# A change to a kernel

A Trainium2 kernel in raw Bass. Each change is traced through the code before it is run; then its result is given, and at the end why.

## The inputs

From the reference program:

~~~python
kernel_name = 'mk_macaron_d2_jaxref_r8_6e0142'
~~~

The reference program's inputs, by name, type and shape:

~~~text
L0_attn_x: float32 [8, 256, 128]
L0_attn_ln_gamma: float32 [128]
L0_attn_ln_beta: float32 [128]
L0_attn_w_qkv: float32 [128, 3072]
L0_attn_w_out: float32 [1024, 128]
L0_attn_b_out: float32 [128]
L0_ffn_ew: float32 [6, 3]
L0_ffn_act_w: float32 [6]
L0_ffn_We: float32 [20, 128, 128]
L0_ffn_be: float32 [20, 128]
L0_ffn_Wq: float32 [6, 128, 128]
L0_ffn_Wk: float32 [6, 128, 128]
L0_ffn_Wv: float32 [6, 128, 128]
L0_ffn_Wo: float32 [6, 128, 128]
L0_ffn_ln_g: float32 [128]
L0_ffn_ln_b: float32 [128]
L1_attn_in_proj_w: float32 [512, 128]
L1_attn_conv1d_w: float32 [256, 1, 4]
L1_attn_conv1d_bias: float32 [256]
L1_attn_x_proj_w: float32 [96, 256]
L1_attn_dt_proj_w: float32 [256, 64]
L1_attn_dt_proj_b: float32 [256]
L1_attn_A_log: float32 [256, 16]
L1_attn_D: float32 [256]
L1_attn_conv1db_w: float32 [256, 1, 4]
L1_attn_conv1db_bias: float32 [256]
L1_attn_x_projb_w: float32 [96, 256]
L1_attn_dt_projb_w: float32 [256, 64]
L1_attn_dt_projb_b: float32 [256]
L1_attn_A_b_log: float32 [256, 16]
L1_attn_D_b: float32 [256]
L1_attn_out_proj_w: float32 [128, 256]
L1_attn_fft_conv_w: float32 [512, 512, 5]
L1_attn_fft_conv_b: float32 [512]
L1_ffn_gate_w: float32 [128, 8]
L1_ffn_w1: float32 [8, 128, 64]
L1_ffn_w2: float32 [8, 64, 128]
L1_ffn_w3: float32 [8, 128, 64]
~~~

## The kernel

This version passes the check below. Parts that the changes do not touch are left out, as marked.

~~~python
from contextlib import ExitStack
import numpy as np
import concourse.bass as bass
from concourse import mybir
F32 = mybir.dt.float32
ALU = mybir.AluOpType
ACT = mybir.ActivationFunctionType
AX = mybir.AxisListType
P = 128
D = 128
B, N = 8, 256
TOK = B * N
TT = TOK // P
NODES = 6
HEADS, DH = 8, 16
SLOT = 32
GROUP = P // SLOT
NG = HEADS // GROUP
# ... lines 19 to 26 left out
class Kernel:
    def __init__(self, nc, d, ctx):
        self.nc, self.d, self.ctx, self.sems = nc, d, ctx, {}
        self.x = self.sb("x", [P, TT, D])
        self.xT = self.sb("xT", [P, TOK])
        self.ident = self.sb("ident", [P, P])
        self.eps = self.sb("eps", [P, 1])
        self.eps6 = self.sb("eps6", [P, 1])
        self.eps2 = self.sb("eps2", [P, 1])
# ... lines 36 to 45 stand in the diff
    def sem(self, name, ctx):
        if id(ctx) not in self.sems:
# ... lines 48 to 51 left out
class Front:
    def __init__(self, k, tag, ctx, banks, y, twice=False, affine=None):
# ... lines 54 to 61 left out
    def root(self):
        k = self.k
        k.nc.scalar.activation(k.sd[:, :], k.mv[:, :, 1], ACT.Sqrt, scale=self.scale, bias=self.eps[:, :]).then_inc(self.sd_sb, 1)
# ... lines 65 to 69 left out
    def center(self, dve, b):
        k = self.k
        if b >= self.bufs:
            dve.wait_ge(self.tp_ps, b - self.bufs + 1)
        for t in (2 * b, 2 * b + 1):
            last = k.nc.vector.tensor_scalar(self.y[:, b % self.bufs, t % 2, :], k.x[:, t, :], k.mv[:, t, 0:1],
                                             k.rs[:, t:t + 1], ALU.subtract, ALU.mult)
        last.then_inc(self.y_sb, 1)
    def turn(self, pe, b):
        k = self.k
        pe.wait_ge(self.y_sb, b + 1)
        for i in range(2):
            last = k.nc.tensor.transpose(self.banks[b // 2][:, (b % 2) * N + i * P:(b % 2) * N + (i + 1) * P], self.y[:, b % self.bufs, i, :], k.ident[:, :])
        last.then_inc(self.tp_ps, 1)
    def evacuate(self, act, pair):
# ... lines 85 to 88 left out
            k.nc.scalar.activation(dst, self.banks[pair], ACT.Identity, scale=self.affine[0], bias=self.affine[1])\
                .then_inc(self.xT_sb, 1)
# ... lines 91 to 96 stand in the diff
class FfnWeights:
    def __init__(self, k, ctx):
# ... lines 99 to 103 left out
        self.bq = k.sb("ffn_bq", [P, NODES], ctx)
        self.bk = k.sb("ffn_bk", [P, NODES], ctx)
# ... lines 106 to 111 stand in the diff
        wn = k.sb("prep_wn", [P, NODES, 8, D], ctx)
        vec = k.sb("prep_vec", [P, 7 * NODES], ctx)
        be = vec[:, 0:3 * NODES].rearrange("p (a c) -> p a c", a=3)
# ... lines 115 to 130 left out
        vec_loaded = k.sem("prep_vec_loaded", ctx)
        stats_sb = k.sem("prep_stats_sb", ctx)
        stats = k.sb("prep_stats", [P, TT, 6], ctx)
        block = ctx.enter_context(nc.Block())
        @block.sync
        def _(sp):
            for c in range(NODES):
                sp.dma_start(wn[:, c, :, :], d["wn"][:, c, :, :]).then_inc(loaded[c], 16)
                if c == 0:
                    sp.dma_start(k.x[:, :, :], d["x"]).then_inc(x_loaded, 16)
                    sp.dma_start(vec[:, :], d["vec"]).then_inc(vec_loaded, 16)
                    sp.dma_start(k.ident[:, :], d["ident"]).then_inc(vec_loaded, 16)
                    sp.dma_start(w.hot[:, :], d["hot"]).then_inc(vec_loaded, 16)
        @block.tensor
        def _(pe):
            for c in range(NODES):
                pe.wait_ge(loaded[c], 16)
                for i in range(3):
                    last = nc.tensor.matmul(ps[:, c, i * D:(i + 1) * D], wn[:, c, i, :], wn[:, c, 3 + i, :], start=True, stop=True)
                last.then_inc(products, 1)
                if c == 0:
                    pe.wait_ge(vec_loaded, 48)
                for i in range(3):
                    last = nc.tensor.matmul(ps[:, 6, 4 * c + i:4 * c + i + 1], wn[:, c, 3 + i, :], be[:, i, c:c + 1], start=True, stop=True)
            last.then_inc(biases, 1)
            pe.wait_ge(bv_sb, 1)
# ... lines 157 to 162 stand in the diff
            nc.vector.memset(k.eps6[:, :], FFN_EPS)
            nc.vector.memset(k.eps2[:, :], LN_EPS * LN_EPS)
            dve.wait_ge(x_loaded, 16)
            for t in range(TT):
                nc.vector.bn_stats(stats[:, t, :], k.x[:, t, :]).then_inc(stats_sb, 1)
            for t in range(TT):
                dve.wait_ge(stats_sb, t + 1)
                nc.vector.bn_aggr(k.mv[:, t, :], stats[:, t, :])
            dve.wait_ge(vec_loaded, 48)
            nc.vector.tensor_scalar(ewq[:, :], ew[:, 0, :], float(DH) ** -0.5, None, ALU.mult).then_inc(scaled, 1)
            nc.vector.tensor_copy(w.identb[:, :], k.ident[:, :])
            dve.wait_ge(scaled, 1)
            for c in range(NODES):
                dve.wait_ge(loaded[c], 16)
                dve.wait_ge(products, c + 1)
                nc.vector.tensor_scalar(w.wq[:, c, :], ps[:, c, 0:D], ewq[:, c:c + 1], None, ALU.mult)
                nc.vector.tensor_scalar(w.wk[:, c, :], ps[:, c, D:2 * D], ew[:, 1, c:c + 1], None, ALU.mult)
                nc.vector.tensor_scalar(w.wv[:, c, :], ps[:, c, 2 * D:3 * D], ew[:, 2, c:c + 1], None, ALU.mult)
                nc.vector.tensor_scalar(w.we[:, c, :], wn[:, c, 7, :], ew[:, 0, c:c + 1], None, ALU.mult)
                nc.vector.tensor_scalar(w.wo[:, c, :], wn[:, c, 6, :], aw[:, c:c + 1], None, ALU.mult)
            dve.wait_ge(biases, 1)
            pb = ps[:, 6, 0:4 * NODES].rearrange("p (c e) -> p c e", e=4)
            nc.vector.tensor_tensor(bv[:, :], pb[:, :, 2], ew[:, 2, :], ALU.mult).then_inc(bv_sb, 1)
            nc.vector.tensor_tensor(w.bq[:, :], pb[:, :, 0], ewq[:, :], ALU.mult)
            nc.vector.tensor_tensor(w.bk[:, :], pb[:, :, 1], ew[:, 1, :], ALU.mult)
            nc.vector.tensor_tensor(beq[:, :], be[:, 0, :], ew[:, 0, :], ALU.mult).then_inc(chain, 1)
            dve.wait_ge(bvo_ps, 1)
            nc.vector.tensor_tensor(bvo[:, :], ps[:, 7, 0:NODES], aw[:, :], ALU.mult).then_inc(chain, 1)
            dve.wait_ge(chain, 2)
            nc.vector.tensor_tensor(w.bo[:, :], bvo[:, :], beq[:, :], ALU.add)
# ... lines 193 to 199 stand in the diff
        self.c, self.b = divmod(n, B)
        self.two = n % 2
def ffn_item(step, lag):
    return Item(step - lag) if 0 <= step - lag < ITEMS else None
def ffn_phase(k, w, tag, following=None):
    nc, d = k.nc, k.d
    with ExitStack() as ctx:
        nodes = [k.xT] + [k.sb(f"{tag}_node{c}", [P, TOK], ctx) for c in range(NODES)]
# ... lines 208 to 214 stand in the diff
        nmx = k.sb(f"{tag}_nmx", [P, 2, HEADS], ctx)
        mr = k.sb(f"{tag}_mr", [P, 2, HEADS], ctx)
        mp = k.sb(f"{tag}_mp", [P, 2, 3, HEADS], ctx, BF16)
# ... lines 218 to 224 left out
        ty = k.sb(f"{tag}_ty", [P, B, 2, D], ctx)
        st6 = k.sb(f"{tag}_st6", [P, B, 2, 6], ctx)
        mv6 = k.sb(f"{tag}_mv6", [P, B, 2, 2], ctx)
        sd6 = k.sb(f"{tag}_sd6", [P, B, 2], ctx)
        rs6 = k.sb(f"{tag}_rs6", [P, B, 2], ctx)
        stx = k.sb(f"{tag}_stx", [P, 2, 2, 6], ctx)
        ny = k.sb(f"{tag}_ny", [P, 4, 2, D], ctx)
        s_bank = [k.psum(f"{tag}_s{i}", [P, GROUP // 2, N], ctx) for i in range(2)]
        t_bank = [k.psum(f"{tag}_t{i}", [P, GROUP, N], ctx) for i in range(2)]
# ... lines 234 to 240 stand in the diff
        s = {n: k.sem(f"{tag}_{n}", ctx) for n in names}
        graph = ExitStack()
        block = graph.enter_context(nc.Block())
        steps = range(ITEMS + TAIL_LAG)
        front = Front(k, tag, ctx, [t_bank[i // 2][:, i % 2 * 2:i % 2 * 2 + 2, :].rearrange("p a n -> p (a n)") for i in range(B // 2)], ny)
# ... lines 246 to 249 left out
        def ending(step, lag):
            n = step - lag - (ITEMS - B)
            return n if 0 <= n < B else None
        def tokens(t, item):
            return t[:, item.b * N:(item.b + 1) * N]
        @block.sync
        def _(sp):
            sp.dma_start(gb[:, :, :], d["ln_gb"].partition_broadcast(P)).then_inc(s["gb_in"], 16)
            for step in steps:
                f = ffn_item(step, 1)
                if f:
                    out = scr[f.two]
                    sp.wait_ge(s["lo_sb"], f.n + 1)
                    if f.n >= 2:
                        sp.wait_ge(s["stack0"], 16 * len(RUNS) * (f.n - 1))
                        sp.wait_ge(s["stack1"], 16 * len(RUNS) * (f.n - 1))
                    sp.dma_start(out.rearrange("t p n -> p t n"), parts[:, f.two, :, :]).then_inc(s["scr_in"], 16)
                    sp.wait_ge(s["scr_in"], 16 * (f.n + 1))
                    for g in range(NG):
                        if f.n >= STACKS:
                            sp.wait_ge(s["st_ps"], 4 * (f.n - STACKS) + 2 * g + 2)
                        row = 0
                        for n in RUNS:
                            src = bass.AP(out.tensor, g * GROUP * N,
                                          [[HEADS * N, n * DH], [(6 - n) * P * N, 2], [N, GROUP], [1, N]])
                            sp.dma_start(stack[row:row + n * DH, f.n % STACKS, :, g * GROUP:(g + 1) * GROUP, :], src)\
                                .then_inc(s[f"stack{g}"], 16)
                            row += n * DH
            if following:
                sp.wait_ge(s["m_in"], 16 * ITEMS)
                for t, n in following.loads:
                    sp.dma_start(t[tuple([slice(None)] * len(t.shape))], d[n]).then_inc(following.loaded, 16)
                sp.dma_start(following.bo[:, :], d["b_out"].partition_broadcast(P)).then_inc(following.loaded, 16)
        @block.tensor
        def _(pe):
            def scores(a, j):
                g, half, pair = j // 4, j // 2 % 2, j % 2
                if j % 4 == 0:
                    pe.wait_ge(s[f"stack{g}"], 16 * len(RUNS) * (a.n + 1))
# ... lines 289 to 292 left out
                for h in range(2):
                    last = nc.tensor.matmul(s_bank[j % 2][:, h, :],
                                            stack[0:ROWS, a.n % STACKS, 0, g * GROUP + pair * 2 + h, half * P:(half + 1) * P],
                                            stack[0:ROWS, a.n % STACKS, 1, g * GROUP + pair * 2 + h, :], start=True, stop=True)
                last.then_inc(s["s_ps"], 1)
            def scores_t(e, i):
# ... lines 299 to 306 stand in the diff
                    pe.wait_ge(s["pt_sb"], e.n * 4 + i - 1)
                for h in range(GROUP):
                    last = nc.tensor.matmul(t_bank[i % 2][:, h, :],
                                            stack[:, e.n % STACKS, 1, g * GROUP + h, half * P:(half + 1) * P],
                                            stack[:, e.n % STACKS, 0, g * GROUP + h, :], start=True, stop=True)
                last.then_inc(s["st_ps"], 1)
            def queries(f):
                if f.c:
                    pe.wait_ge(s["node_sb"], f.n - B + 1)
# ... lines 316 to 319 left out
                elif f.n:
                    pe.wait_ge(s["qf_sb"], f.n)
# ... lines 322 to 325 left out
                last.then_inc(s["qk_ps"], 1)
# ... lines 327 to 347 left out
            def context(u):
                e, m = (Item(x) if x < ITEMS else None for x in (u.n + 1, u.n + 2))
# ... lines 350 to 356 left out
                for g in range(NG):
                    for half in range(2):
                        for h in range(GROUP):
                            last = nc.tensor.matmul(act_bank[h * SLOT:(h + 1) * SLOT, g * N:(g + 1) * N],
                                                    v[:, u.two, half, h * NG + g, :],
                                                    pt[:, u.two, g, half, h, :], start=half == 0, stop=half == 1,
                                                    tile_position=(0, h * SLOT))
                last.then_inc(s["ctx_ps"], 1)
            def output(o):
                f = Item(o.n + OUT_LAG) if o.n + OUT_LAG < ITEMS else None
                if f:
                    pe.wait_ge(s["qf_sb"], f.n + 1)
# ... lines 369 to 372 left out
            def tail(r):
                pe.wait_ge(s["node_sb"], ITEMS - B + r + 1)
                pe.wait_ge(s["mx_sb"], 8 * min(ITEMS, ITEMS - B + r + TAIL_LAG - SCORE_LAG))
                if r:
                    pe.wait_ge(s["ty_sb"], r)
                for half in range(2):
                    last = nc.tensor.transpose(s_bank[1][:, half, 0:P],
                                               nodes[NODES][:, r * N + half * P:r * N + (half + 1) * P], k.ident[:, :])
# ... lines 381 to 442 left out
        @block.scalar
        def _(act):
            def exponent(e, i):
                g, half = divmod(i, 2)
                act.wait_ge(s["st_ps"], e.n * 4 + i + 1)
                if e.n >= 2 and i == 0:
# ... lines 449 to 454 stand in the diff
                u, o = ffn_item(step, SUM_LAG), ffn_item(step, OUT_LAG)
                if u:
                    exponent(u, 3)
                if e:
                    exponent(e, 0)
# ... lines 460 to 466 stand in the diff
                    last.then_inc(s["qf_sb"], 1)
                r = ending(step, TAIL_LAG)
                if r in rooted:
                    n = len(rooted[r])
                    act.wait_ge(s["mv6_sb"], r + 1)
                    nc.scalar.activation(sd6[:, r + 1 - n:r + 1, :], mv6[:, r + 1 - n:r + 1, :, 1], ACT.Sqrt, bias=k.eps6[:, :])\
                        .then_inc(s["sd6_sb"], n)
                if m:
# ... lines 475 to 479 left out
                    nc.scalar.activation(mrow[:, m.two, :], mrow_ps, ACT.Copy).then_inc(s["mrow_sb"], 1)
                if e:
# ... lines 482 to 484 left out
                    else:
                        act.wait_ge(s["v_zero"], 2)
                    nc.scalar.activation(v[:, e.two, :, :, 0:DH],
                                         act_bank[:, 0:N].rearrange("p (a h e) -> p a h e", a=2, h=HEADS),
                                         ACT.Copy).then_inc(s["v_sb"], 1)
                if m:
# ... lines 491 to 498 stand in the diff
                if e:
# ... lines 500 to 511 left out
        @block.vector
        def _(dve):
            def row_max(a, j):
# ... lines 515 to 519 left out
                nc.vector.tensor_reduce(mx[:, a.two, half, head:head + 2], s_bank[j % 2][:, :, :], AX.X, ALU.max)\
# ... lines 521 to 534 left out
            def center(r):
                dve.wait_ge(s["tok_ps"], r + 1)
                for half in range(2):
                    nc.vector.bn_stats(st6[:, r, half, :], s_bank[1][:, half, 0:P]).then_inc(s["st6_sb"], 1)
                for half in range(2):
                    dve.wait_ge(s["st6_sb"], 2 * r + half + 1)
                    last = nc.vector.bn_aggr(mv6[:, r, half, :], st6[:, r, half, :])
                last.then_inc(s["mv6_sb"], 1)
                dve.wait_ge(s["mv6_sb"], r + 1)
                dve.wait_ge(s["gb_sb"], 1)
                for half in range(2):
                    last = nc.vector.scalar_tensor_tensor(ty[:, r, half, :], s_bank[1][:, half, 0:P], mv6[:, r, half, 0:1],
                                                          gb[:, 0, :], ALU.subtract, ALU.mult)
                last.then_inc(s["ty_sb"], 1)
            def add(r):
# ... lines 550 to 554 left out
                for t in (2 * r, 2 * r + 1):
                    nc.vector.scalar_tensor_tensor(k.x[:, t, :], ty[:, r, t % 2, :], rs6[:, r, t % 2:t % 2 + 1], k.x[:, t, :],
                                                   ALU.mult, ALU.add).then_inc(s["x_sb"], 1)
                for t in (2 * r, 2 * r + 1):
                    dve.wait_ge(s["x_sb"], t + 1)
                    nc.vector.bn_stats(stx[:, r % 2, t % 2, :], k.x[:, t, :]).then_inc(s["stx_sb"], 1)
# ... lines 561 to 576 stand in the diff
                if draining(step):
                    if o:
                        by_token(o)
                        invert(o)
                    if r is not None:
                        center(r)
# ... lines 583 to 587 left out
                if r is not None:
                    center(r)
                if o:
                    by_token(o)
                for j in range(8):
                    if a:
                        row_max(a, j)
                    if o and j == 0:
# ... lines 596 to 603 stand in the diff
        def _(pool):
            def negate(m):
# ... lines 606 to 608 left out
                nc.gpsimd.tensor_scalar(nmx[:, :, :], mx[:, m.two, :, :], -1.0, None, ALU.mult).then_inc(s["nmx_sb"], 1)
# ... lines 610 to 614 left out
                nc.gpsimd.tensor_tensor(mr[:, :, :], nmx[:, :, :], mp[:, :, 0, :], ALU.subtract).then_inc(s["mr_sb"], 1)
# ... lines 616 to 618 left out
                nc.gpsimd.tensor_tensor(mp[:, :, 2, :], mr[:, :, :], mp[:, :, 1, :], ALU.subtract).then_inc(s["mp_sb"], 1)
            def split(f):
                pool.wait_ge(s["qf_sb"], f.n + 1)
# ... lines 622 to 635 stand in the diff
                pool.wait_ge(s["rsum_sb"], o.n + 1)
                if o.n:
                    pool.wait_ge(s["cf_sb"], o.n)
                nc.gpsimd.tensor_tensor(cn[:, :, :, :].rearrange("p j g e -> p g j e"), ct[:, :, :, 0:DH],
                                        rsum[:, :, :].rearrange("p g (j o) -> p g j o", o=1).broadcast_to([P, NG, N // SLOT, DH]),
                                        ALU.mult).then_inc(s["cn_sb"], 1)
            nc.gpsimd.memset(v[:, :, :, :, SUMROW:SLOT], 0.0).then_inc(s["v_zero"], 1)
            pool.wait_ge(s["v_zero"], 1)
            nc.gpsimd.memset(v[:, :, :, :, SUMROW:SUMROW + 1], 1.0).then_inc(s["v_zero"], 1)
            for step in steps:
                f, m, o = ffn_item(step, 0), ffn_item(step, MAX_LAG), ffn_item(step, OUT_LAG)
                if m:
# ... lines 648 to 654 stand in the diff
                    nc.gpsimd.tensor_scalar(gb[:, :, :], gb[:, :, :], 0.5, None, ALU.mult).then_inc(s["gb_sb"], 1)
                    pool.wait_ge(s["gb_sb"], 1)
                if ITEMS - B <= step < ITEMS:
                    xs = k.x[:, 2 * (step - ITEMS + B):2 * (step - ITEMS + B) + 2, :]
                    nc.gpsimd.tensor_tensor(xs, xs, gb[:, 1:2, :].broadcast_to([P, 2, D]), ALU.add).then_inc(s["xb_sb"], 1)
        graph.close()
HA, DA = 16, 64
QUADS = HA // 4
HALF = DA // 2
UNITS_A = B * QUADS
SOFT_LAG, TURN_LAG, PROJ_LAG = 2, 3, 4
VBUFS = 4
class Unit:
    def __init__(self, n):
        self.n = n
        self.b, self.p = divmod(n, QUADS)
        self.two = n % 2
def attn_unit(step, lag):
    return Unit(step - lag) if 0 <= step - lag < UNITS_A else None
# ... lines 674 to 683 left out
def attn_phase(k, a):
    nc, d = k.nc, k.d
    wqk, wv, wo, rope, bo = a.wqk, a.wv, a.wo, a.rope, a.bo
    with ExitStack() as ctx:
# ... lines 688 to 693 left out
        rinv = k.sb("at_rinv", [P, 2, 8], ctx)
        pr = k.sb("at_pr", [P, 2, 8, N], ctx)
# ... lines 696 to 703 left out
        names = ["stx_sb", "bias", "proj_ps", "rope_sb", "rot_sb", "v_ps", "v_sb", "sc_ps", "mx_sb", "nmx_sb",
                 "pr_sb", "rinv_sb", "pn01_sb", "pn23_sb", "tp_ps", "pt_sb", "cx_ps", "cx_sb", "op_ps", "x_sb"]
        s = {n: k.sem(f"at_{n}", ctx) for n in names}
        block = ctx.enter_context(nc.Block())
        front = Front(k, "at", ctx, [tp[pair % 2][:, :, :].rearrange("p a n -> p (a n)") for pair in range(B // 2)], ny, twice=True,
                      affine=(a.gb[:, 0:1], a.gb[:, 1:2]))
        steps = range(UNITS_A + PROJ_LAG + 1)
# ... lines 711 to 713 left out
        @block.tensor
        def _(pe):
# ... lines 716 to 735 left out
            def scores(m):
# ... lines 737 to 739 left out
                for qh in range(2):
                    for half in range(2):
                        for h in range(4):
                            rows = slice(h * HALF, (h + 1) * HALF)
# ... lines 744 to 747 left out
            def turn(t, h):
                pe.wait_ge(s[("pn01_sb", "pn23_sb")[h // 2]], t.n + 1)
                if t.n or h >= 2:
                    pe.wait_ge(s["pt_sb"], 4 * t.n + h - 1)
                else:
                    pe.wait_ge(front.xT_sb, B // 2 - 1 + h)
# ... lines 754 to 773 left out
            def project_out(o):
                pe.wait_ge(s["cx_sb"], o.n + 1)
                for half in range(2):
                    for pair in range(2):
                        last = nc.tensor.matmul(vc[:, 0, half * P:(half + 1) * P], cx[:, o.two, pair, half * P:(half + 1) * P],
# ... lines 779 to 783 left out
            for step in steps:
# ... lines 785 to 809 left out
                if step == 2:
                    for b in range(4, B):
# ... lines 812 to 814 left out
        @block.vector
        def _(dve):
            def rotate(f, which):
# ... lines 818 to 820 left out
                for i in range(2):
                    last = nc.vector.tensor_tensor(turned[:, which, i, :, :], projected(f, which)[:, :, :],
                                                   rope[:, i:i + 1, :].broadcast_to([P, 2, N]), ALU.mult)
                last.then_inc(s["rope_sb"], 1)
            def row_max(m, h):
                if h == 0:
                    dve.wait_ge(s["sc_ps"], m.n + 1)
                nc.vector.tensor_reduce(mx[:, m.two, 2 * h:2 * h + 2], sc[h][:, :, :], AX.X, ALU.max).then_inc(s["mx_sb"], 1)
            def negate(m, pair):
                dve.wait_ge(s["mx_sb"], 4 * m.n + 2 * pair + 2)
                nc.vector.tensor_scalar(nmx[:, m.two, 4 * pair:4 * pair + 4], mx[:, m.two, 4 * pair:4 * pair + 4], -scale,
                                        None, ALU.mult).then_inc(s["nmx_sb"], 1)
            def invert(m, pair):
                dve.wait_ge(s["pr_sb"], 4 * m.n + 2 * pair + 2)
                nc.vector.reciprocal(rinv[:, m.two, 4 * pair:4 * pair + 4], rsum[:, m.two, 4 * pair:4 * pair + 4])\
                    .then_inc(s["rinv_sb"], 1)
            def normalize(m):
                dve.wait_ge(s["rinv_sb"], 2 * m.n + 1)
                for i in range(4):
# ... lines 840 to 845 stand in the diff
                    dve.wait_ge(s["x_sb"], o.n)
                if o.p == 0:
# ... lines 848 to 859 left out
            for b in range(2):
                front.center(dve, b)
            dve.wait_ge(a.loaded, 16 * (len(a.loads) + 1))
            for step in steps:
# ... lines 864 to 873 left out
                if m:
                    row_max(m, 3)
                    negate(m, 1)
# ... lines 877 to 882 stand in the diff
                    for b in range(2 * step + 2, 2 * step + 4):
                        front.center(dve, b)
# ... lines 885 to 887 left out
        @block.gpsimd
        def _(pool):
            def rotate(f, which):
                pool.wait_ge(s["rope_sb"], 2 * f.n + which + 1)
                if f.n >= 2:
                    pool.wait_ge(s["sc_ps"], f.n - 1)
                nc.gpsimd.tensor_tensor(rot[:, f.two, which, 0, :], turned[:, which, 0, 0, :], turned[:, which, 1, 1, :],
                                        ALU.subtract).then_inc(s["rot_sb"], 1)
                nc.gpsimd.tensor_tensor(rot[:, f.two, which, 1, :], turned[:, which, 0, 1, :], turned[:, which, 1, 0, :],
                                        ALU.add).then_inc(s["rot_sb"], 1)
            def normalize(m):
                pool.wait_ge(s["rinv_sb"], 2 * m.n + 2)
                for i in range(4, 8):
                    last = nc.gpsimd.tensor_scalar(pr[:, m.two, i, :], pr[:, m.two, i, :], rinv[:, m.two, i:i + 1],
                                                   None, ALU.mult)
                last.then_inc(s["pn23_sb"], 1)
            for step in steps:
# ... lines 905 to 911 stand in the diff
                if f and f.p == 1:
                    pool.wait_ge(front.y_sb, f.b + 1)
                    xs = k.x[:, 2 * f.b:2 * f.b + 2, :]
                    nc.gpsimd.tensor_tensor(xs, xs, bo[:, :].rearrange("p (o d) -> p o d", o=1).broadcast_to([P, 2, D]), ALU.add)\
                        .then_inc(s["bias"], 1)
        @block.scalar
        def _(act):
# ... lines 919 to 923 left out
            def context(o):
# ... lines 925 to 927 left out
                nc.scalar.activation(cx[:, o.two, :, :], vc[:, :, :], ACT.Copy).then_inc(s["cx_sb"], 1)
            def exponent(m, h):
# ... lines 930 to 932 left out
                for i in (2 * h, 2 * h + 1):
                    last = nc.scalar.activation(pr[:, m.two, i, :], sc[h][:, i % 2, :], ACT.Exp, scale=scale,
                                                bias=nmx[:, m.two, i:i + 1], accum_out=rsum[:, m.two, i:i + 1])
# ... lines 936 to 941 stand in the diff
                t, o = attn_unit(step, TURN_LAG), attn_unit(step, PROJ_LAG)
                if t:
# ... lines 944 to 960 left out
                if t:
                    context(t)
# ... lines 963 to 968 stand in the diff
def moe_phase(k, tag, following=None):
    nc, d = k.nc, k.d
    EH = EXPERTS * HID
    CH = EH // P
    with ExitStack() as ctx:
# ... lines 974 to 994 left out
        front = Front(k, tag, ctx, [t[:, :] for t in a1 + a3], ny)
        names = ["loaded", "stored", "stx_sb", "lg_ps", "mx_sb", "sub_sb", "exp_sb", "tot_sb", "inv_sb", "pr_sb", "best_sb", "two_sb",
                 "rest_sb", "gate_sb", "a_ps", "u_sb", "g_sb", "h_sb", "tp_ps", "hT_sb", "y_ps", "x_sb"]
        s = {n: k.sem(f"{tag}_{n}", ctx) for n in names}
        block = ctx.enter_context(nc.Block())
        loads = [(wg, "gate_w"), (w1, "w1"), (w3, "w3"), (w2, "w2")]
        parts = (slice(0, GATE_A), slice(GATE_A, TT))
# ... lines 1002 to 1005 left out
        @block.sync
        def _(sp):
            for t, n in loads:
                sp.dma_start(t[tuple([slice(None)] * len(t.shape))], d[n]).then_inc(s["loaded"], 16)
            if following:
                for t, n in following.loads:
                    sp.dma_start(t[tuple([slice(None)] * len(t.shape))], d[n]).then_inc(following.loaded, 16)
                sp.dma_start(following.wc[:, :, :, :], d["cvr"].partition_broadcast(P)).then_inc(following.loaded, 16)
            else:
                for g in range(TT // 4):
                    sp.wait_ge(s["x_sb"], 4 * g + 4)
                    sp.dma_start(d["out"][:, 4 * g:4 * g + 4, :], k.x[:, 4 * g:4 * g + 4, :]).then_inc(s["stored"], 16)
                sp.wait_ge(s["stored"], 16 * (TT // 4))
        @block.tensor
        def _(pe):
            def logits(g):
                for t in range(parts[g].start, parts[g].stop):
                    pe.wait_ge(front.xT_sb, t // 4 + 1)
                    last = nc.tensor.matmul(logits_ps[g][:, t, :], k.xT[:, t * P:(t + 1) * P], wg[:, :], start=True, stop=True)
                last.then_inc(s["lg_ps"], 1)
            def up(t):
                if t >= 2:
                    pe.wait_ge(s["u_sb"], t - 1)
                else:
                    pe.wait_ge(front.xT_sb, B // 2)
                nc.tensor.matmul(a1[t % 2][:, :], k.xT[:, t * P:(t + 1) * P], w1[:, :], start=True, stop=True)
                nc.tensor.matmul(a3[t % 2][:, :], k.xT[:, t * P:(t + 1) * P], w3[:, :], start=True, stop=True).then_inc(s["a_ps"], 1)
            def turn(t):
                pe.wait_ge(s["h_sb"], t + 1)
                if t >= 2:
                    pe.wait_ge(s["hT_sb"], t - 1)
                for c in range(CH):
                    last = nc.tensor.transpose(tp[t % 2][:, c, :], h[:, t % 2, c * P:(c + 1) * P], k.ident[:, :])
                last.then_inc(s["tp_ps"], 1)
            def down(t):
                pe.wait_ge(s["hT_sb"], t + 1)
                if t >= 2:
                    pe.wait_ge(s["x_sb"], t - 1)
                else:
                    pe.wait_ge(s["sub_sb"], 2)
                for c in range(CH):
                    last = nc.tensor.matmul(yp[t % 2][:, 0:D], hT[:, t % 2, c, :], w2[:, c, :], start=c == 0, stop=c == CH - 1)
                last.then_inc(s["y_ps"], 1)
            for b in range(B):
                front.turn(pe, b)
            pe.wait_ge(s["loaded"], 16 * len(loads))
            logits(0)
            for step in steps:
                f, t = tile(step, 0), tile(step, TURN_E)
                if t is not None:
                    turn(t)
                if f is not None:
                    up(f)
                if t is not None:
                    down(t)
                if step == 1:
                    logits(1)
        @block.gpsimd
        def _(pool):
            for t in range(TT):
                pool.wait_ge(s["g_sb"], t + 1)
                if t >= 2:
                    pool.wait_ge(s["tp_ps"], t - 1)
                nc.gpsimd.tensor_tensor(h[:, t % 2, :], u1[:, t % 2, :], u3[:, t % 2, :], ALU.mult).then_inc(s["h_sb"], 1)
        @block.scalar
        def _(act):
            def exponent(g):
                act.wait_ge(s["sub_sb"], g + 1)
                nc.scalar.activation(lg[:, parts[g], :], lg[:, parts[g], :], ACT.Exp).then_inc(s["exp_sb"], 1)
            front.root()
            for pair in range(B // 2):
                front.evacuate(act, pair)
            exponent(0)
            for step in steps:
                f, t = tile(step, 0), tile(step, TURN_E)
                if t is not None:
                    act.wait_ge(s["tp_ps"], t + 1)
                    if t >= 2:
                        act.wait_ge(s["y_ps"], t - 1)
                    nc.scalar.activation(hT[:, t % 2, :, :], tp[t % 2][:, :, :], ACT.Copy).then_inc(s["hT_sb"], 1)
                if f is not None:
                    act.wait_ge(s["u_sb"], f + 1)
                    nc.scalar.activation(u1[:, f % 2, :], u1[:, f % 2, :], ACT.Silu).then_inc(s["g_sb"], 1)
                if step == 1:
                    exponent(1)
        @block.vector
        def _(dve):
            def gates(g):
# ... lines 1094 to 1099 left out
                nc.vector.tensor_tensor(lg[:, own, :], logits_ps[g][:, own, :], wide(mx), ALU.subtract).then_inc(s["sub_sb"], 1)
# ... lines 1101 to 1105 left out
                nc.vector.tensor_tensor(lg[:, own, :], lg[:, own, :], wide(inv), ALU.mult).then_inc(s["pr_sb"], 1)
# ... lines 1107 to 1115 left out
                nc.vector.tensor_tensor(gate[:, own, :], lg[:, own, :], rest[:, own, :], ALU.subtract).then_inc(s["gate_sb"], 1)
# ... lines 1117 to 1190 left out
def mamba_phase(k, w):
# ... lines 1192 to 1196 left out
    with ExitStack() as ctx:
# ... lines 1198 to 1237 left out
        block = ctx.enter_context(nc.Block())
# ... lines 1239 to 1249 left out
        def _(pe):
# ... lines 1251 to 1342 left out
            def spread(m, un, which):
                r, g = divmod(un, SU)
                bank, name, read = ((b_bank, "b_ps", "dbu_sb"), (c_bank, "c_ps", "hc_sb"))[which]
                if un == 0 and m.b == 0:
                    pe.wait_ge(norm.xT_sb, B // 2)
# ... lines 1348 to 1438 left out
        def _(act):
# ... lines 1440 to 1464 left out
            def softplus(f, rs):
# ... lines 1466 to 1473 left out
                nc.scalar.activation(e[:, rs, :, :], e[:, rs, :, :], ACT.Exp, scale=-1.0).then_inc(s["exp_sb"], inc)
                if f.b == 0 and rs.start == 0:
                    nc.scalar.activation(an[:, :, :, :], an[:, :, :, :], ACT.Exp).then_inc(s["an_exp"], 1)
# ... lines 1477 to 1521 left out
            def step(f, m, o):
# ... lines 1523 to 1529 left out
                if o:
                    act.wait_ge(s["sq2_sb"], o.b + 1)
                    nc.scalar.activation(vv[:, :, :], vv[:, :, :], ACT.Sqrt).then_inc(s["v_sb"], 1)
                for slot in range(UNITS):
# ... lines 1534 to 1549 left out
                    if o and slot == 2:
                        act.wait_ge(s["mv_sb"], DC * (o.b + 1))
                        nc.scalar.activation(sd[:, :], mv[:, :, 1], ACT.Sqrt, bias=k.eps[:, :]).then_inc(s["sd_sb"], 1)
# ... lines 1553 to 1585 left out
        def _(dve):
# ... lines 1587 to 1601 left out
            def front(f, slot):
                if slot == 4 and f.b == 0:
                    dve.wait_ge(s["an_exp"], 1)
                    nc.vector.tensor_scalar(an[:, :, :, :], an[:, :, :, :], -1.0, None, ALU.mult).then_inc(s["consts"], 1)
# ... lines 1606 to 1608 left out
            def scan(m, un):
# ... lines 1610 to 1621 left out
                for c in range(DC):
                    flat = hb[:, c, :, :].rearrange("p i n -> p (i n)")
                    dve.wait_ge(s["dbu_sb"], DC * (n - 1) + c + 1)
                    nc.vector.tensor_tensor_scan(flat, da[:, un % 2, c, :, :].rearrange("p i n -> p (i n)"), flat, 0.0,
                                                 ALU.mult, ALU.add).then_inc(s["scan_sb"], 1)
                dve.wait_ge(s["c_ps"], n)
                for c in range(DC):
                    dve.wait_ge(s["scan_sb"], DC * (n - 1) + c + 1)
                    nc.vector.tensor_tensor(hb[:, c, :, :], hb[:, c, :, :], c_bank[:, :, :], ALU.mult).then_inc(s["hc_sb"], 1)
            def energy(o):
                dve.wait_ge(s["f_sb"], FREQ * (o.b + 1))
                nc.vector.scalar_tensor_tensor(vv[:, :, :], sq[:, :, 0:N], 1.0, sq[:, :, N:2 * N], ALU.mult, ALU.add).then_inc(s["sq2_sb"], 1)
            def strengths(o):
# ... lines 1635 to 1638 left out
                nc.vector.scalar_tensor_tensor(zo[:, :], zm[:, :], -1.0, zm[:, :], ALU.mult, ALU.max).then_inc(s["zo_sb"], 1)
# ... lines 1640 to 1644 left out
            def gather(o):
# ... lines 1646 to 1649 left out
                nc.vector.tensor_tensor(yf[:, :, :], y_bank[:, :, :], sz[:, o.parity, :, :], ALU.mult).then_inc(s["ym_sb"], 1)
# ... lines 1651 to 1656 left out
            def combine(o):
# ... lines 1658 to 1663 left out
                nc.vector.scalar_tensor_tensor(nm[:, :], mv[:, :, 0], -1.0, rs[:, :], ALU.mult, ALU.mult).then_inc(s["nm_sb"], 1)
# ... lines 1665 to 1719 left out
        def _(pool):
# ... lines 1721 to 1733 left out
            def parts(f, r):
# ... lines 1735 to 1738 left out
                nc.gpsimd.tensor_tensor(bcr[:, :], bcf[:, :], bc[:, f.parity, r, :], ALU.subtract).then_inc(s["bcr_sb"], 1)
# ... lines 1740 to 1780 left out
def layout(i):
# ... lines 1782 to 1795 left out
    rows = lambda m: m.reshape(-1, P, m.shape[1]).transpose(1, 0, 2)
# ... lines 1797 to 1861 left out
~~~

## The check

Each version is built for the chip and then run in the instruction-level simulator with its race detector on. The run must end, and the outputs must be finite and agree with the reference within bounds. A version can fail by a data race, a semaphore race, a deadlock, NaN or inf, wrong values, a read of memory that it has not written, or a refusal by the build. The simulator fills memory that was never written with NaN and refuses most reads of bytes that still belong to an earlier tile.

## Change 1, to the kernel above

~~~diff
--- before.py
+++ after.py
@@ -36,10 +36,13 @@
         self.mv = self.sb("mv", [P, TT, 2])
         self.sd = self.sb("sd", [P, TT])
         self.rs = self.sb("rs", [P, TT])
+        self.spare = self.sb("spare", [P, 1])
     def sb(self, name, shape, ctx=None, dt=F32):
         return (ctx or self.ctx).enter_context(self.nc.sbuf_tensor(f"sb_{name}", shape, dt))
     def psum(self, name, shape, ctx, dt=F32):
         return ctx.enter_context(self.nc.psum_tensor(f"ps_{name}", shape, dt))
+    def preload(self, function):
+        self.nc.scalar.activation(self.spare[:, :], self.ident[:, 0:1], function)
     def clear(self, phase):
         self.nc.clear_and_free_semaphores(self.sems.pop(phase))
         self.nc.all_engine_barrier()
@@ -91,6 +94,8 @@
         else:
             k.nc.scalar.activation(dst, self.banks[pair], ACT.Copy).then_inc(self.xT_sb, 1)
 BF16 = mybir.dt.bfloat16
+STACKS = 5
+SPLIT_FIRST = 2
 RUNS = (3, 2, 1)
 ROWS = sum(RUNS) * DH
 MAXROWS = 3 * HEADS
@@ -106,6 +111,7 @@
         self.bo = k.sb("ffn_bo", [P, NODES], ctx)
         self.identb = k.sb("ffn_identb", [P, P], ctx, BF16)
         self.hot = k.sb("ffn_hot", [P, HEADS], ctx)
+        self.stack = k.sb("ffn_stack", [P, STACKS, 2, HEADS, N], ctx, BF16)
 def ffn_prepare(k, w):
     nc, d = k.nc, k.d
     with ExitStack() as ctx:
@@ -157,6 +163,17 @@
             for c in range(NODES):
                 last = nc.tensor.matmul(ps[:, 7, c:c + 1], wn[:, c, 6, :], bv[:, c:c + 1], start=True, stop=True)
             last.then_inc(bvo_ps, 1)
+        @block.gpsimd
+        def _(pool):
+            nc.gpsimd.memset(w.stack[ROWS:P, :, 0, :, :], 0.0)
+            pool.wait_ge(vec_loaded, 48)
+            for p in range(STACKS):
+                nc.gpsimd.tensor_copy(w.stack[ROWS:P, p, 1, :, :],
+                                      w.hot[ROWS:P, :].rearrange("p (h o) -> p h o", o=1).broadcast_to([P - ROWS, HEADS, N]))
+        @block.scalar
+        def _(act):
+            act.wait_ge(vec_loaded, 48)
+            k.preload(ACT.Sqrt)
         @block.vector
         def _(dve):
             nc.vector.memset(k.eps[:, :], LN_EPS)
@@ -193,7 +210,6 @@
 ITEMS = NODES * B
 SCORE_LAG, MAX_LAG, EXP_LAG, SUM_LAG, OUT_LAG = 2, 3, 4, 5, 6
 TAIL_LAG = OUT_LAG + 1
-STACKS = 5
 class Item:
     def __init__(self, n):
         self.n = n
@@ -208,7 +224,7 @@
         qf = k.sb(f"{tag}_qf", [P, 2, 2, N], ctx)
         parts = k.sb(f"{tag}_parts", [P, 2, 6, N], ctx, BF16)
         r1 = k.sb(f"{tag}_r1", [P, 2, N], ctx)
-        stack = k.sb(f"{tag}_stack", [P, STACKS, 2, HEADS, N], ctx, BF16)
+        stack = w.stack
         scr = [nc.dram_tensor(f"{tag}_scr{i}", (6, P, N), BF16).ap() for i in range(2)]
         v = k.sb(f"{tag}_v", [P, 2, 2, HEADS, SLOT], ctx)
         mx = k.sb(f"{tag}_mx", [P, 2, 2, HEADS], ctx)
@@ -234,7 +250,7 @@
         act_bank = k.psum(f"{tag}_a", [P, 512], ctx)
         mix_bank = k.psum(f"{tag}_d", [P, 512], ctx)
         mrow_ps = act_bank[0:MAXROWS, N:2 * N]
-        names = ["rows_set", "hot_set", "v_zero", "qk_ps", "qf_sb", "hi_sb", "r1_sb", "mid_sb", "lo_sb", "scr_in", "stack0", "stack1",
+        names = ["first_hi_sb", "first_r1_sb", "first_mid_sb", "v_zero", "qk_ps", "qf_sb", "hi_sb", "r1_sb", "mid_sb", "lo_sb", "scr_in", "stack0", "stack1",
                  "v_ps", "v_sb", "s_ps", "mx_sb", "nmx_sb", "m1_sb", "mr_sb", "m2_sb", "mp_sb", "m_ps", "mrow_sb", "m_in",
                  "st_ps", "pt_sb", "ctx_ps", "ct_sb", "rsum_sb", "cn_sb", "cf_sb", "out_ps", "node_sb",
                  "gb_in", "gb_sb", "xb_sb", "tok_ps", "st6_sb", "mv6_sb", "ty_sb", "sd6_sb", "rs6_sb", "x_sb", "stx_sb", "mvx_sb"]
@@ -299,8 +315,6 @@
                 g, half = divmod(i, 2)
                 if i == 0:
                     pe.wait_ge(s["m_in"], 16 * (e.n + 1))
-                    if e.n < STACKS:
-                        pe.wait_ge(s["hot_set"], e.n + 1)
                     if e.n == 0:
                         pe.wait_ge(front.xT_sb, B // 2)
                 if e.n * 4 + i >= 2:
@@ -449,6 +463,7 @@
                     act.wait_ge(s["ctx_ps"], e.n - 1)
                 nc.scalar.activation(pt[:, e.two, g, half, :, :], t_bank[i % 2][:, :, :], ACT.Exp).then_inc(s["pt_sb"], 1)
             front.root()
+            k.preload(ACT.Exp)
             front.evacuate(act, 0)
             for step in steps:
                 f, m, e = ffn_item(step, 0), ffn_item(step, MAX_LAG), ffn_item(step, EXP_LAG)
@@ -460,7 +475,10 @@
                 if f:
                     act.wait_ge(s["qk_ps"], f.n + 1)
                     if f.n >= 2:
-                        act.wait_ge(s["r1_sb"], f.n - 1)
+                        if f.n - 2 < SPLIT_FIRST:
+                            act.wait_ge(s["first_r1_sb"], f.n - 1)
+                        else:
+                            act.wait_ge(s["r1_sb"], f.n - 1 - SPLIT_FIRST)
                     for i, bias in enumerate((w.bq, w.bk)):
                         last = nc.scalar.activation(qf[:, f.two, i, :], mix_bank[:, i * N:(i + 1) * N], ACT.Identity,
                                                     bias=bias[:, f.c:f.c + 1])
@@ -491,8 +509,6 @@
                     act.wait_ge(s["mrow_sb"], m.n + 1)
                     if m.n >= STACKS:
                         act.wait_ge(s["st_ps"], 4 * (m.n - STACKS) + 4)
-                    else:
-                        act.wait_ge(s["rows_set"], m.n + 1)
                     nc.scalar.dma_start(stack[ROWS:ROWS + MAXROWS, m.n % STACKS, 0, :, :],
                                         mrow[:, m.two, :].rearrange("p (o n) -> p o n", o=1).broadcast_to([MAXROWS, HEADS, N]))\
                         .then_inc(s["m_in"], 16)
@@ -561,16 +577,26 @@
                 for t in (2 * r, 2 * r + 1):
                     dve.wait_ge(s["stx_sb"], t + 1)
                     nc.vector.bn_aggr(k.mv[:, t, :], stx[:, r % 2, t % 2, :])
-            def rows(p):
-                nc.vector.memset(stack[ROWS:P, p, 0, :, :], 0.0).then_inc(s["rows_set"], 1)
-                nc.vector.tensor_copy(stack[ROWS:P, p, 1, :, :],
-                                      w.hot[ROWS:P, :].rearrange("p (h o) -> p h o", o=1).broadcast_to([P - ROWS, HEADS, N]))\
-                    .then_inc(s["hot_set"], 1)
+            def split(f):
+                dve.wait_ge(s["qf_sb"], f.n + 1)
+                nc.vector.tensor_copy(parts[:, f.two, 0:6:5, :], qf[:, f.two, :, :]).then_inc(s["first_hi_sb"], 1)
+                dve.wait_ge(s["first_hi_sb"], f.n + 1)
+                if f.n:
+                    dve.wait_ge(s["lo_sb"], f.n)
+                nc.vector.tensor_tensor(r1[:, :, :], qf[:, f.two, :, :], parts[:, f.two, 0:6:5, :], ALU.subtract)\
+                    .then_inc(s["first_r1_sb"], 1)
+                dve.wait_ge(s["first_r1_sb"], f.n + 1)
+                nc.vector.tensor_copy(parts[:, f.two, 1:5:3, :], r1[:, :, :]).then_inc(s["first_mid_sb"], 1)
+                dve.wait_ge(s["first_mid_sb"], f.n + 1)
+                nc.vector.tensor_tensor(parts[:, f.two, 2:4, :], r1[:, :, :], parts[:, f.two, 1:5:3, :], ALU.subtract)\
+                    .then_inc(s["lo_sb"], 1)
             front.invert(dve)
-            for b in range(B):
+            for b in range(B // 2):
                 front.center(dve, b)
-            for p in range(2):
-                rows(p)
+            split(Item(0))
+            for b in range(B // 2, B):
+                front.center(dve, b)
+            split(Item(1))
             for step in steps:
                 a, o = ffn_item(step, SCORE_LAG), ffn_item(step, OUT_LAG)
                 r = ending(step, TAIL_LAG)
@@ -596,8 +622,6 @@
                         invert(o)
                     if o and j == 3:
                         by_dim(o)
-                if a and a.n + 2 < STACKS:
-                    rows(a.n + 2)
                 for n in added.get(r, ()):
                     add(n)
         @block.gpsimd
@@ -622,14 +646,14 @@
                 if f.n >= 2:
                     pool.wait_ge(s["scr_in"], 16 * (f.n - 1))
                 nc.gpsimd.tensor_copy(parts[:, f.two, 0:6:5, :], qf[:, f.two, :, :]).then_inc(s["hi_sb"], 1)
-                pool.wait_ge(s["hi_sb"], f.n + 1)
+                pool.wait_ge(s["hi_sb"], f.n + 1 - SPLIT_FIRST)
                 if f.n:
                     pool.wait_ge(s["lo_sb"], f.n)
                 nc.gpsimd.tensor_tensor(r1[:, :, :], qf[:, f.two, :, :], parts[:, f.two, 0:6:5, :], ALU.subtract)\
                     .then_inc(s["r1_sb"], 1)
-                pool.wait_ge(s["r1_sb"], f.n + 1)
+                pool.wait_ge(s["r1_sb"], f.n + 1 - SPLIT_FIRST)
                 nc.gpsimd.tensor_copy(parts[:, f.two, 1:5:3, :], r1[:, :, :]).then_inc(s["mid_sb"], 1)
-                pool.wait_ge(s["mid_sb"], f.n + 1)
+                pool.wait_ge(s["mid_sb"], f.n + 1 - SPLIT_FIRST)
                 nc.gpsimd.tensor_tensor(parts[:, f.two, 2:4, :], r1[:, :, :], parts[:, f.two, 1:5:3, :], ALU.subtract)\
                     .then_inc(s["lo_sb"], 1)
             def normalize(o):
@@ -648,7 +672,7 @@
                     negate(m)
                 if o:
                     normalize(o)
-                if f:
+                if f and f.n >= SPLIT_FIRST:
                     split(f)
                 if step == ITEMS - B:
                     pool.wait_ge(s["gb_in"], 16)
@@ -840,6 +864,12 @@
                     last = nc.vector.tensor_scalar(pr[:, m.two, i, :], pr[:, m.two, i, :], rinv[:, m.two, i:i + 1],
                                                    None, ALU.mult)
                 last.then_inc(s["pn01_sb"], 1)
+            def normalize_last(m):
+                dve.wait_ge(s["rinv_sb"], 2 * m.n + 2)
+                for i in range(4, 8):
+                    last = nc.vector.tensor_scalar(pr[:, m.two, i, :], pr[:, m.two, i, :], rinv[:, m.two, i:i + 1],
+                                                   None, ALU.mult)
+                last.then_inc(s["pn23_sb"], 1)
             def add(o):
                 dve.wait_ge(s["op_ps"], o.n + 1)
                 if o.n:
@@ -877,6 +907,8 @@
                     invert(m, 0)
                     normalize(m)
                     invert(m, 1)
+                    if m.n == UNITS_A - 1:
+                        normalize_last(m)
                 if f:
                     rotate(f, 1)
                 if step < B // 2 - 1:
@@ -905,7 +937,7 @@
                 f, m = attn_unit(step, 0), attn_unit(step, SOFT_LAG)
                 if f:
                     rotate(f, 0)
-                if m:
+                if m and m.n < UNITS_A - 1:
                     normalize(m)
                 if f:
                     rotate(f, 1)
@@ -936,6 +968,7 @@
                 last.then_inc(s["pr_sb"], 1)
             act.wait_ge(a.loaded, 16 * (len(a.loads) + 1))
             front.root()
+            k.preload(ACT.Exp)
             front.evacuate(act, 0)
             for step in steps:
                 f, m = attn_unit(step, 0), attn_unit(step, SOFT_LAG)
@@ -963,6 +996,7 @@
                 if step in (1, 2):
                     for pair in range(step, 2 * step):
                         front.evacuate(act, pair)
+            k.preload(ACT.Sqrt)
 EXPERTS, HID = 8, 64
 GATE_A = 4
 TURN_E, DONE_E = 2, 3
~~~

### Trace

1. Hunks in order.
- `Kernel`: new `spare` [P,1] and `preload`, which writes `spare` from `ident[:, 0:1]`.
- Constants: `STACKS` moves up and `SPLIT_FIRST = 2` is new.
- `FfnWeights`: `ffn_stack`, 5·2·8·256·2 = 40960 bytes per partition.
- `ffn_prepare`: a Pool block fills rows 96..127 of the stack, and an ACT block preloads Sqrt.
- `ffn_phase`: `stack = w.stack`; semaphores `rows_set`, `hot_set` go and `first_hi_sb`, `first_r1_sb`, `first_mid_sb` come. The PE wait on `hot_set`, the ACT wait on `rows_set` and DVE `rows` are removed. An Exp preload is added, and the ACT wait before `qf` is divided.
- DVE gains `split` for items 0 and 1, called between the centers and after them. Pool `split` starts at item 2 with shifted counts.
- `attn_phase`: DVE `normalize_last` for unit 31, Pool stops at unit 30, and ACT gets two preloads.

2. Names. `BF16`, `STACKS`, `SPLIT_FIRST` and `ROWS` = 6·16 = 96 are module level, and `P`, `N`, `HEADS` are older. `w.stack` is made in `FfnWeights`, before both the preparation and the phase. Nothing printed still uses `rows_set` or `hot_set`.

3. Stack fill. Does Pool read `w.hot` early? `pool.wait_ge(vec_loaded, 48)` covers vec, ident and hot at 16 each, the full count. The memset touches plane 0 and the copies plane 1, so they do not overlap. Both operands are in SBUF and start at partition 96, on engine instructions GpSimd can execute. The fp32-to-bf16 conversion is done by `tensor_copy`, not by a DMA.

4. Removed waits. `rows_set` held the ACT DMA that writes rows 96..119 of plane 0 until the memset ended. `hot_set` held `scores_t` for items 0 to 4. Both writers now sit in the preparation's `nc.Block()`, which is left before `ffn_phase`. The DVE writes of `w.wo` and `w.bo` cross the same boundary with no semaphore of their own.
Can later items damage the prepared rows? The sync DMAs write rows 0..95 (48+32+16), and the ACT DMA writes 96..119 of plane 0 only. Rows 120..127 stay zero and plane 1 keeps the hot pattern. For m=5 the wait is `st_ps` ≥ 4, item 0's four groups. A second call with the same weights finds the same contents, and each item's rows 96..119 are replaced before `m_in` lets `scores_t` read.

5. Split counts. DVE item 0: `qf_sb`≥1, hi, `first_hi_sb`≥1, r1, `first_r1_sb`≥1, mid, `first_mid_sb`≥1, `lo_sb` becomes 1. Item 1: the same with 2, and r1 waits `lo_sb`≥1. Each same-engine read after write has its wait, which VectorE needs according to the Trainium skill's "VectorE: DVE Perf Modes".
Pool item 2: `scr_in`≥16 frees `parts[0]`, and `hi_sb`≥1 is its first increment. Then `lo_sb`≥2 comes before r1 is rewritten, `r1_sb`≥1, `mid_sb`≥1, and `lo_sb` becomes 3. Item 47: `hi_sb`≥46, its 46th increment.

6. Can two engines on `lo_sb` satisfy one wait differently? DVE brings it to 2. Pool's first increment comes after its own wait for 2. The values are therefore reached in one order, and sync's `f.n + 1` keeps its meaning. The shared `scr_in` increments are in series as well, since sync waits each one out.

7. ACT's `qf` reuse. f=2 waits `first_r1_sb`≥1 and f=3 waits ≥2. f=4 waits `r1_sb`≥1, item 2, and f=47 waits ≥44, item 45. Slots are n%2, so each count names the right former reader. The hi copy reads `qf` too, but precedes the r1 operation behind a semaphore.

8. Deadlock in the FFN front. `ny` holds 4 buffers, and DVE centers 0..3 before blocking on `qf_sb`≥1. ACT needs pair 0 evacuated (turns 0 and 1), then `qk_ps`≥1 from `queries(0)`. If PE ran all eight turns before `queries(0)`, turn(4) would wait `y_sb`≥5, which DVE posts only after `split(0)`, and nothing could move. The PE main loop is among the lines left out (381 to 442), as are ACT's later evacuations (500 to 511). ACT evacuates only pair 0 before its step loop, which fits an interleaved front without proving one. Item 1 also lies in pair 0 (b=1); when `split(1)` waits, all eight centers are issued. The first half stays open.

9. Moved work on DVE. Items 0 and 1 are split before the DVE step loop. `row_max` of item 0 needs scores, which need stack DMAs of item 0, which need `lo_sb`≥1: already issued. For `qf_sb`≥2, item 0's `mix_bank` is released by `qf_sb`≥1, not by any later DVE operation in the printed lines.

10. Preloads. The first reads `ident` after `vec_loaded` 48. Exp of 0 or 1 and Sqrt of 0 or 1 are finite, and nothing reads `spare`. In attention it is written twice on ACT. The first write precedes increments such as `xT_sb` and `pr_sb`, which PE and DVE wait for before feeding ACT again. ACT's queue is strict FIFO per the Trainium skill's "TensorE: Matmul & The Clock Gate", and the later ACT waits depend on those increments. The two writes are ordered.

11. `normalize_last`. Unit 31: `pr_sb` ≥128 precedes `invert(31, 1)`, and `rinv_sb`≥64 precedes the four scalings. Slots 4..7 of `pr[:, 1]` are disjoint from `normalize`'s 0..3. Pool gives `pn23_sb` 31 increments and DVE the 32nd, matching PE's `t.n + 1`.
Can DVE's increment arrive before Pool's 31st, so that turn(30) passes wrongly? Unlike `lo_sb`, no direct wait joins the two. At step 33 ACT handles t=30 and m=31, with `if t:` first. If evacuation of turn(30,2) or (30,3) precedes exponent(31,3), then `pr_sb`=128 already implies turn(30,2) passed on Pool's count. Lines 944 to 960 are left out. `pt_sb` is counted four per unit with a two-deep lead, which suits alternation of evacuations and exponents, but the exact order is unseen.

12. Space. The FFN phase total barely changes, because `{tag}_stack` had the same 40960 bytes. Preparation adds 40 KiB beside 24 KiB of `prep_wn`. Whether `w` lives through attention, MoE or Mamba is in omitted lines, so that total cannot be formed.

13. Weighing. The printed lines show every shifted count right and every removed wait replaced by the block boundary. The riskiest new accesses are DVE's 32nd `pn23_sb` increment, closed on the visible side by `dve.wait_ge(s["pr_sb"], 4 * m.n + 2 * pair + 2)` behind ACT's stream, and the early `split(Item(0))`, which would deadlock if PE's turns were not interleaved. No failure follows from a printed line. The forecast is a pass, with a front deadlock, a `pn23_sb` race and space as the residual risks.

Verdict before the run: it passes the check (chance of passing: 73 in 100).

### Result

The version passed the check.

## Why change 1 passed

A near version failed with a semaphore race:

~~~text
SemaphoreRace: Pool (I-7447) increments semaphore 104:f0_hi_sb from 2 to 3 and is not ordered after DVE (I-6030)'s wait for it >= 2, which can be met by DVE (I-6028) (incremented it to 2) and also by this update: on hardware the wait may pass after either.
~~~

From that version to this one:

~~~diff
--- before.py
+++ after.py
@@ -96,4 +96,5 @@
 BF16 = mybir.dt.bfloat16
 STACKS = 5
+SPLIT_FIRST = 2
 RUNS = (3, 2, 1)
 ROWS = sum(RUNS) * DH
@@ -250,5 +251,5 @@
         mix_bank = k.psum(f"{tag}_d", [P, 512], ctx)
         mrow_ps = act_bank[0:MAXROWS, N:2 * N]
-        names = ["v_zero", "qk_ps", "qf_sb", "hi_sb", "r1_sb", "mid_sb", "lo_sb", "scr_in", "stack0", "stack1",
+        names = ["first_hi_sb", "first_r1_sb", "first_mid_sb", "v_zero", "qk_ps", "qf_sb", "hi_sb", "r1_sb", "mid_sb", "lo_sb", "scr_in", "stack0", "stack1",
                  "v_ps", "v_sb", "s_ps", "mx_sb", "nmx_sb", "m1_sb", "mr_sb", "m2_sb", "mp_sb", "m_ps", "mrow_sb", "m_in",
                  "st_ps", "pt_sb", "ctx_ps", "ct_sb", "rsum_sb", "cn_sb", "cf_sb", "out_ps", "node_sb",
@@ -475,5 +476,8 @@
                     act.wait_ge(s["qk_ps"], f.n + 1)
                     if f.n >= 2:
-                        act.wait_ge(s["r1_sb"], f.n - 1)
+                        if f.n - 2 < SPLIT_FIRST:
+                            act.wait_ge(s["first_r1_sb"], f.n - 1)
+                        else:
+                            act.wait_ge(s["r1_sb"], f.n - 1 - SPLIT_FIRST)
                     for i, bias in enumerate((w.bq, w.bk)):
                         last = nc.scalar.activation(qf[:, f.two, i, :], mix_bank[:, i * N:(i + 1) * N], ACT.Identity,
@@ -576,13 +580,13 @@
             def split(f):
                 dve.wait_ge(s["qf_sb"], f.n + 1)
-                nc.vector.tensor_copy(parts[:, f.two, 0:6:5, :], qf[:, f.two, :, :]).then_inc(s["hi_sb"], 1)
-                dve.wait_ge(s["hi_sb"], f.n + 1)
+                nc.vector.tensor_copy(parts[:, f.two, 0:6:5, :], qf[:, f.two, :, :]).then_inc(s["first_hi_sb"], 1)
+                dve.wait_ge(s["first_hi_sb"], f.n + 1)
                 if f.n:
                     dve.wait_ge(s["lo_sb"], f.n)
                 nc.vector.tensor_tensor(r1[:, :, :], qf[:, f.two, :, :], parts[:, f.two, 0:6:5, :], ALU.subtract)\
-                    .then_inc(s["r1_sb"], 1)
-                dve.wait_ge(s["r1_sb"], f.n + 1)
-                nc.vector.tensor_copy(parts[:, f.two, 1:5:3, :], r1[:, :, :]).then_inc(s["mid_sb"], 1)
-                dve.wait_ge(s["mid_sb"], f.n + 1)
+                    .then_inc(s["first_r1_sb"], 1)
+                dve.wait_ge(s["first_r1_sb"], f.n + 1)
+                nc.vector.tensor_copy(parts[:, f.two, 1:5:3, :], r1[:, :, :]).then_inc(s["first_mid_sb"], 1)
+                dve.wait_ge(s["first_mid_sb"], f.n + 1)
                 nc.vector.tensor_tensor(parts[:, f.two, 2:4, :], r1[:, :, :], parts[:, f.two, 1:5:3, :], ALU.subtract)\
                     .then_inc(s["lo_sb"], 1)
@@ -643,12 +647,12 @@
                     pool.wait_ge(s["scr_in"], 16 * (f.n - 1))
                 nc.gpsimd.tensor_copy(parts[:, f.two, 0:6:5, :], qf[:, f.two, :, :]).then_inc(s["hi_sb"], 1)
-                pool.wait_ge(s["hi_sb"], f.n + 1)
+                pool.wait_ge(s["hi_sb"], f.n + 1 - SPLIT_FIRST)
                 if f.n:
                     pool.wait_ge(s["lo_sb"], f.n)
                 nc.gpsimd.tensor_tensor(r1[:, :, :], qf[:, f.two, :, :], parts[:, f.two, 0:6:5, :], ALU.subtract)\
                     .then_inc(s["r1_sb"], 1)
-                pool.wait_ge(s["r1_sb"], f.n + 1)
+                pool.wait_ge(s["r1_sb"], f.n + 1 - SPLIT_FIRST)
                 nc.gpsimd.tensor_copy(parts[:, f.two, 1:5:3, :], r1[:, :, :]).then_inc(s["mid_sb"], 1)
-                pool.wait_ge(s["mid_sb"], f.n + 1)
+                pool.wait_ge(s["mid_sb"], f.n + 1 - SPLIT_FIRST)
                 nc.gpsimd.tensor_tensor(parts[:, f.two, 2:4, :], r1[:, :, :], parts[:, f.two, 1:5:3, :], ALU.subtract)\
                     .then_inc(s["lo_sb"], 1)
@@ -669,5 +673,5 @@
                 if o:
                     normalize(o)
-                if f and f.n >= 2:
+                if f and f.n >= SPLIT_FIRST:
                     split(f)
                 if step == ITEMS - B:
~~~

The place most easily broken is the division of the split between two engines: DVE does items 0 and 1, Pool does items 2 to 47. Pool reaches its hi copy for item 2 after `qf_sb` ≥ 3 and `scr_in` ≥ 16, and neither is ordered after DVE's own wait for item 1's hi copy. In the near version both engines incremented `hi_sb`. The message names it: Pool's update from 2 to 3 is not ordered after DVE's wait for >= 2, which DVE's own increment was meant to meet. In the printed lines Pool's update is not ordered after DVE's second increment either, so it could come first and help meet DVE's wait before item 1's hi copy is done.

In this version DVE increments and waits on `first_hi_sb`, `first_r1_sb` and `first_mid_sb`. Pool keeps `hi_sb`, `r1_sb` and `mid_sb`, with `f.n + 1 - SPLIT_FIRST`. ACT chooses by `f.n - 2 < SPLIT_FIRST`: `first_r1_sb` for f = 2 and 3, `r1_sb` ≥ 1 from f = 4.

`lo_sb` stays shared and is sound. Pool waits for `lo_sb` ≥ 2 before its r1 subtraction, so its first increment, to 3, follows DVE's second. DVE's only wait on it, ≥ 1, precedes that second increment in DVE's program. Sync's wait for 1 comes before the `scr_in` ≥ 16 that Pool needs. Its wait for 2 is not ordered before Pool's increment to 3 by any printed wait, but that increment cannot come before the count is 2, so it cannot let the wait pass early; the pass shows the checker accepts the sharing.

The trace in hindsight. The forecast was right. Steps 5, 6 and 7 decided it: the counts of the private semaphores, then Pool's wait for `lo_sb` ≥ 2 before its first increment. Step 6 did not ask what `hi_sb` would do if it were shared, which is the near version's fault. Step 10 says of the attention preloads "The first write precedes increments such as `xT_sb` and `pr_sb`"; they follow it in ACT's program, and the printed lines show PE and DVE waiting for them, but ACT's own later waits are among the lines left out. Steps 8 and 11 rested on left-out PE and ACT lines, and step 12 could not form the total. The pass settles the front deadlock, the order of the 31st and 32nd `pn23_sb` increments and the space, for the build and the simulator. On a chip: not run.

To carry over. When the first items of a stage move to another engine, give each engine its own semaphores for its internal steps and recount every reader's value; a semaphore may stay shared where each increment that a wait does not count is ordered after that wait or after the increments it counts, as when the engine of the later items waits for the last count of the engine of the first items before its own first increment.
